# A change to a kernel

A Trainium2 kernel in Tile for eight cores. Each change is traced through the code before it is run; then its result is given, and at the end why.

## The inputs

From the reference program:

~~~python
kernel_name = 'mk_xattn_seq_d2_seqx_r2_835238'
~~~

The reference program's inputs, by name, type and shape, before any split over the cores:

~~~text
x: bfloat16 [2, 2048, 512]
ctx_1024: bfloat16 [2, 77, 512]
L0_xattn_sa_wq: bfloat16 [512, 512]
L0_xattn_sa_wk: bfloat16 [512, 512]
L0_xattn_sa_wv: bfloat16 [512, 512]
L0_xattn_sa_wo: bfloat16 [512, 512]
L0_xattn_ca_wq: bfloat16 [512, 512]
L0_xattn_ca_wk: bfloat16 [512, 512]
L0_xattn_ca_wv: bfloat16 [512, 512]
L0_xattn_ca_wo: bfloat16 [512, 512]
L0_xattn_g_sa: bfloat16 [512]
L0_xattn_b_sa: bfloat16 [512]
L0_xattn_g_qca: bfloat16 [512]
L0_xattn_b_qca: bfloat16 [512]
L0_xattn_g_kca: bfloat16 [512]
L0_xattn_b_kca: bfloat16 [512]
L0_xattn_g_vca: bfloat16 [512]
L0_xattn_b_vca: bfloat16 [512]
L0_xattn_g_out: bfloat16 [512]
L0_xattn_b_out: bfloat16 [512]
L0_xattn_ffn_w1: bfloat16 [2048, 512]
L0_xattn_ffn_b1: bfloat16 [2048]
L0_xattn_ffn_w2: bfloat16 [512, 2048]
L0_xattn_ffn_b2: bfloat16 [512]
L1_xattn_W_qkv: bfloat16 [1536, 512]
L1_xattn_b_qkv: bfloat16 [1536]
L1_xattn_W_o: bfloat16 [512, 512]
L1_xattn_b_o: bfloat16 [512]
L1_xattn_ln_gamma: bfloat16 [512]
L1_xattn_ln_beta: bfloat16 [512]
~~~

## The kernel

This version passes the check below. Parts that the changes do not touch are left out, as marked.

~~~python
import math
import concourse.bass as bass
import concourse.tile as tile
from concourse import mybir
from concourse.masks import make_identity
BF = mybir.dt.bfloat16
F32 = mybir.dt.float32
HF = mybir.dt.float16
I32 = mybir.dt.int32
ACTF = mybir.ActivationFunctionType
ALU = mybir.AluOpType
ENG = mybir.EngineType
ALL = ("core_a", "core_b", "hbm")
SCALE = 1.0 / math.sqrt(32.0)
SHIFT_SA = 60.0
SHIFT_CA = 45.0
SHIFT_L1 = 0.0
EPS = 1e-5
NK = 77
R_MIN = math.exp(-75.0)
R_MAX = math.exp(62.0)
def input_shard_spec():
    d = {"x": (None, ALL, None)}
    for n in ("sa_wo", "ca_wq", "ca_wk", "ca_wv", "ca_wo", "ffn_w1", "ffn_w2"):
        d["L0_xattn_" + n] = (ALL, None)
    d["L1_xattn_W_o"] = (ALL, None)
    return d
def kernel(tc, ins, outs):
# ... lines 29 to 33 left out
    with ExitStack() as es:
        cst = es.enter_context(tc.tile_pool(name="cst", bufs=1))
        pst_stack = ExitStack()
        pst = pst_stack.enter_context(tc.tile_pool(name="pst", bufs=8, space=bass.MemoryType.PSUM))
        _n = [0]
        def C(shape, dt, name):
            return cst.tile(shape, dt, name=name)
        def S(shape, dt, name):
            return stp.tile(shape, dt, name=name)
        def bank():
            _n[0] += 1
            return pst.tile([128, 512], F32, name=f"bk{_n[0]}", tag="bk")
        def slot():
            _n[0] += 1
            return ps.tile([128, 1024], F32, name=f"sc{_n[0]}", tag="sc")
        def tlslot():
            _n[0] += 1
            return ptl.tile([128, 512], F32, name=f"tl{_n[0]}", tag="tl")
        def accslot():
            _n[0] += 1
            return pacc.tile([128, 512], F32, name=f"acc{_n[0]}", tag="acc")
        w_names = ["so", "cq", "co", "lq", "lo"]
        W = {n: C([128, 4, 512], HF, "W" + n) for n in w_names}
        W1 = C([128, 4, 2048], HF, "W1")
        W2 = C([128, 16, 512], HF, "W2")
        KV = [C([128, 8, 520], HF, f"KV{h}") for h in range(4)]
        KD = [nc.dram_tensor(f"kvd{h}", [128, 8, 520], HF) for h in range(4)]
        KCD = [nc.dram_tensor(f"kcd{l}", [8, 64, 2 * NK], HF) for l in range(2)]
        vca = [C([NK, 8, 2, 2, 33], HF, f"vca{l}") for l in range(2)]
        KE = [nc.dram_tensor(f"kve{h}", [128, 8, 520], HF) for h in range(4)]
        YF = [nc.dram_tensor(f"yf{i}", [8, 128, 512], BF) for i in range(4)]
        FL = C([1, 8, 64], F32, "FL")
        YD = [nc.dram_tensor(f"yd{i}", [8, 128, 512], BF) for i in range(3)]
        YS = [C([128, 8, 256], BF, f"YS{i}") for i in range(2)]
# ... lines 68 to 71 left out
        NS = 26
# ... lines 73 to 75 left out
        sem_i = [0]
        def allgather(pairs):
            s = cc.sems[sem_i[0]]
            sem_i[0] += 1
            tot = 0
            for dst, src, pat in pairs:
                tot += cc.remote_dma_broadcast_einops(dst, src, remote_sem=s, repeat=pat)
            cc.wait_inc(s, tot, acquire=[d for d, _, _ in pairs])
        stp2 = es.enter_context(tc.tile_pool(name="stp2", bufs=1))
        st_stack = ExitStack()
        stp = st_stack.enter_context(tc.tile_pool(name="stp", bufs=1))
        es.enter_context(tc.manual_schedule())
        def P2(shape, dt, name):
            return stp2.tile(shape, dt, name=name)
        q0 = C([128, 4, 512], HF, "q0")
        xt = S([128, 4, 512], BF, "xt")
        x = ins["x"]
        def load_x(b):
            nc.sync.dma_start(
                out=xt[:, 2 * b : 2 * b + 2, :], in_=x[b, :, :].rearrange("(t p) d -> p t d", p=128)
            )
        raw = {n: S([128, 4, 512], BF, "raw" + n) for n in ("sk", "sv", "sq")}
        def load_raw(n):
            nc.sync.dma_start(out=raw[n][:], in_=L0("sa_w" + n[1])[:, :].rearrange("(j p) d -> p j d", p=128))
# ... lines 100 to 109 left out
        ident = C([128, 128], BF, "ident")
        make_identity(nc, ident[:])
        identh = C([128, 128], HF, "identh")
# ... lines 113 to 115 left out
        KVs = [stp2.tile([128, 4, 520], HF, name=f"KVs{b}", tag=f"KVs{b}") for b in range(2)]
# ... lines 117 to 122 left out
        def bcast(pool, n, src, parts=128):
            t = pool.tile([parts, 512], BF, name="bc" + n)
            nc.sync.dma_start(out=t[:], in_=src.partition_broadcast(parts))
            return t
        def rstd(dst, var):
            nc.gpsimd.tensor_scalar(out=dst, in0=var, scalar1=EPS, scalar2=None, op0=ALU.add)
            nc.gpsimd.tensor_tensor(out=dst, in0=dst, in1=mhalf[0 : dst.shape[0], 0 : dst.shape[1]], op=ALU.pow)
        def psbf(t, n, dt=BF):
            return t[:].bitcast(dt)[:, 0:n]
        pwarm = bank()
        for i in range(10):
            nc.tensor.matmul(pwarm[:], lhsT=q0[:, 0, 0:128], rhs=zero, start=True, stop=True)
        gbsa = stp2.tile([128, 2, 512], BF, name="gbsa", tag="gz")
        for i, n in enumerate(("g_sa", "b_sa")):
            nc.sync.dma_start(out=gbsa[:, i, :], in_=L0(n)[:].partition_broadcast(128))
        ctx = P2([NK, 2, 512], BF, "ctx")
        nc.sync.dma_start(out=ctx[:], in_=ins["ctx_1024"].rearrange("b p d -> p b d"))
        off = 8
        PC = {}
# ... lines 142 to 150 left out
        nprow2 = off
        stk = {}
        PAIRS = [("ck", "cv"), ("so", "cq"), ("co", "lo"), ("lk", "lv"), ("lq", None)]
        LOFF = {"lq": 0, "lk": 512, "lv": 1024}
        pid = nc.sync.partition_id()
        for pr in PAIRS:
# ... lines 157 to 180 left out
        QT = C([128, 2, 4, 256], HF, "QT")
        Wt = {n: S([128, 4, 512], HF, "Wt" + n) for n in ("sk", "sv", "sq")}
        pcol1 = S([128, 8], F32, "pcol1")
        def trans_w(n):
            for g in range(2):
                p = bank()
                pv = psbf(p, 1024).rearrange("p (c o) -> p c o", c=2)
                for c in range(2):
                    for j in range(4):
                        nc.tensor.transpose(
                            pv[:, c, j * 128 : (j + 1) * 128],
                            raw[n][:, j, (2 * g + c) * 128 : (2 * g + c + 1) * 128], ident[:],
                        )
                evac("act" if g == 0 else "dve", Wt[n][:, 2 * g : 2 * g + 2, :], pv)
        def evac(eng, o, i):
            if eng == "act":
                nc.scalar.copy(out=o, in_=i)
            else:
                nc.vector.tensor_copy(out=o, in_=i)
        def ln_rows(b):
            st = stp.tile([128, 2, 6], F32, name=f"st{b}", tag="st", bufs=2)
            mv = stp.tile([128, 2, 2], F32, name=f"mv{b}", tag="mv", bufs=2)
            rs = stp.tile([128, 2], F32, name=f"rs{b}", tag="rs", bufs=2)
            z = stp.tile([128, 2, 512], HF, name=f"z{b}", tag="z0", bufs=2)
            for t in range(2):
                nc.vector.bn_stats(out=st[:, t, :], in_=xt[:, 2 * b + t, :])
                nc.vector.bn_aggr(out=mv[:, t, :], in_=st[:, t, :])
            rstd(rs[:], mv[:, :, 1])
            for t in range(2):
                nc.vector.tensor_scalar(
                    out=z[:, t, :], in0=xt[:, 2 * b + t, :], scalar1=mv[:, t, 0:1], scalar2=rs[:, t : t + 1],
                    op0=ALU.subtract, op1=ALU.mult,
                )
            return z
        def make_q0(b, z):
            for t in range(2):
                nc.vector.tensor_tensor(out=q0[:, 2 * b + t, :], in0=z[:, t, :], in1=gbsa[:, 0, :], op=ALU.mult)
                nc.vector.tensor_tensor(out=q0[:, 2 * b + t, :], in0=q0[:, 2 * b + t, :], in1=gbsa[:, 1, :], op=ALU.add)
        def trans_x(b, z):
            xn = stp.tile([128, 4, 256], HF, name=f"xn{b}", tag="xn", bufs=2)
            for g in range(2):
                p = bank()
                pv = psbf(p, 512, HF).rearrange("p (c r) -> p c r", c=2)
                for t in range(2):
                    for cc_ in range(2):
                        c = 2 * g + cc_
                        nc.tensor.transpose(
                            pv[:, cc_, t * 128 : (t + 1) * 128], z[:, t, c * 128 : (c + 1) * 128], identh[:]
                        )
                for cc_ in range(2):
                    c = 2 * g + cc_
                    if g == 0:
                        nc.scalar.activation(
                            out=xn[:, c, :], in_=pv[:, cc_, :], func=ACTF.Identity,
                            bias=pcol1[:, 4 + c : 5 + c], scale=pcol1[:, c : c + 1],
                        )
                    else:
                        nc.vector.tensor_scalar(
                            out=xn[:, c, :], in0=pv[:, cc_, :], scalar1=pcol1[:, c : c + 1],
                            scalar2=pcol1[:, 4 + c : 5 + c], op0=ALU.mult, op1=ALU.add,
                        )
            return xn
        def proj_t(w, xn, dst):
            for g in range(2):
                pk = bank()
                for hh in range(2):
                    hg = 2 * g + hh
                    for c in range(4):
                        nc.tensor.matmul(
                            pk[:, hh * 256 : (hh + 1) * 256], lhsT=Wt[w][:, c, hg * 128 : (hg + 1) * 128],
                            rhs=xn[:, c, :], start=(c == 0), stop=(c == 3),
                        )
                evac("act" if g == 0 else "dve", dst[:, 2 * g : 2 * g + 2, 0:256],
                     pk[:].rearrange("p (h k) -> p h k", h=2))
        def proj_v(b, xn):
            for t in range(2):
                pvv = bank()
                for c in range(4):
                    nc.tensor.matmul(
                        pvv[:], lhsT=xn[:, c, t * 128 : (t + 1) * 128], rhs=Wt["sv"][:, c, :],
                        start=(c == 0), stop=(c == 3),
                    )
                o = KVs[b][:, :, 256 + t * 132 : 256 + (t + 1) * 132].rearrange("p h (e d) -> p h e d", d=33)[:, :, :, 0:32]
                evac("act" if t == 0 else "dve", o, pvv[:].rearrange("p (h e d) -> p h e d", h=4, e=4))
        p = bank()
        nc.tensor.transpose(psbf(p, 8), prow1[0:8, :], ident[0:8, 0:8])
        nc.scalar.copy(out=pcol1[:], in_=psbf(p, 8))
        z_0 = ln_rows(0)
        trans_w("sk")
        xn_0 = trans_x(0, z_0)
        trans_w("sv")
        proj_t("sk", xn_0, KVs[0])
        proj_v(0, xn_0)
        for hg in range(4):
            allgather([(KV[hg][:], KVs[0][:, hg, :], "R p f -> S p R f")])
        z_1 = ln_rows(1)
        trans_w("sq")
        proj_t("sq", xn_0, QT[:, 0, :, :])
        xn_1 = trans_x(1, z_1)
        proj_t("sk", xn_1, KVs[1])
        proj_v(1, xn_1)
        proj_t("sq", xn_1, QT[:, 1, :, :])
        make_q0(0, z_0)
        make_q0(1, z_1)
        st_stack.close()
        pst_stack.close()
        ps = es.enter_context(tc.tile_pool(name="ps", bufs=3, space=bass.MemoryType.PSUM, reuse_waits="tile"))
        pacc = es.enter_context(tc.tile_pool(name="pacc", bufs=1, space=bass.MemoryType.PSUM, reuse_waits="tile"))
        ptl = es.enter_context(tc.tile_pool(name="ptl", bufs=1, space=bass.MemoryType.PSUM, reuse_waits="tile"))
        wk = es.enter_context(tc.tile_pool(name="at", bufs=1, reuse_waits="tile"))
        pcol = C([128, 64], F32, "pcol")
        kcT = [C([128, 4, 2, NK], HF, f"kcT{l}") for l in range(2)]
        zc_ = stp2.tile([128, 2, 512], HF, name="zc", tag="gz")
        zc = zc_[0:NK, :, :]
        zkT = P2([128, 4, 2, NK], HF, "zkT")
        zvT = P2([128, 4, 2, NK], HF, "zvT")
        cT = P2([128, 4, 2, NK], HF, "cT")
        W12s = stp2.tile([128, 4, 520], HF, name="W12s", tag="KVs0")
        W12v = W12s[:].rearrange("p a b -> p (a b)")
        W1s = W12v[:, 0:1024].rearrange("p (c o) -> p c o", c=4)
        W2s = W12v[:, 1024:2048].rearrange("p (c o) -> p c o", c=16)
        def col(n, i):
            o = PC[n][0] + i
            return pcol[:, o : o + 1]
# ... lines 305 to 308 left out
        SEM = 0.2
        def mm(o, lhsT, rhs, **kw):
            n = 1
            for d in rhs.shape[1:]:
                n *= d
            M.pe += max(n, 48) * lhsT.shape[0] / 128 / 1950
            nc.tensor.matmul(o, lhsT=lhsT, rhs=rhs, **kw)
        def tp(o, i, idt):
            M.pe += i.shape[1] / 1950
            nc.tensor.transpose(o, i, idt)
        def dve(dur, after=None):
            M.dve = max(M.dve, (M.pe if after is None else after) + SEM) + dur
            return M.dve
        bk = {"tl": [False, 0.0], 0: [False, 0.0], 1: [False, 0.0], 2: [False, 0.0]}
        slot_n = [0]
        endp = [False]
        def getp():
            kind = yield "ps"
            bk[kind][0] = True
            if kind == "tl":
                return tlslot(), kind
            slot_n[0] += 1
            return slot(), kind
        def rel(kind, at=None):
            bk[kind][0] = False
            bk[kind][1] = (M.dve if at is None else at) + SEM
        kvw = {}
        def prep_kv(l):
            w = kvw[l]
            src_k, src_v = (zkT, zvT) if l == 0 else (cT, cT)
            kl = P2([64, 2, NK], HF, f"kl{l}")
            vl = P2([NK, 2, 2, 33], HF, f"vl{l}")
            ks = P2([64, 2, 1], F32, f"ks{l}")
            nc.gpsimd.memset(vl[:, :, :, 32:33], 1.0)
            p, ph = yield from getp()
            pv = p[0:64, 0 : 2 * NK].rearrange("p (b k) -> p b k", b=2)
            for c in range(4):
                mm(pv, w[:, c, 0:64], src_k[:, c, :, :], start=(c == 0), stop=(c == 3))
            nc.vector.reduce_sum(ks[:, :, 0], pv, axis=mybir.AxisListType.X)
            nc.vector.tensor_scalar(out=ks[:], in0=ks[:], scalar1=-1.0 / NK, scalar2=None, op0=ALU.mult)
            nc.vector.tensor_tensor(out=kl[:], in0=pv, in1=ks[:].to_broadcast([64, 2, NK]), op=ALU.add)
            rel(ph, dve(1.2))
            allgather([(KCD[l][:, :, :], kl[:].rearrange("p b k -> p (b k)"), "R p f -> S R p f")])
            nc.sync.dma_start(
                out=kcT[l][:].rearrange("p h b k -> p h (b k)"),
                in_=KCD[l][:, :, :].rearrange("(h two) p f -> (two p) h f", two=2),
            )
            yield None
            p, ph = yield from getp()
            for b in range(2):
                for c in range(4):
                    mm(
                        p[0:NK, b * 64 : (b + 1) * 64], src_v[:, c, b, :], w[:, c, 64:128],
                        start=(c == 0), stop=(c == 3),
                    )
            pvv = p[0:NK, 0:128].rearrange("p (b h d) -> p b h d", b=2, d=32)
            if l == 0:
                nc.vector.tensor_copy(out=vl[:, :, :, 0:32], in_=pvv)
            else:
                for b in range(2):
                    nc.vector.tensor_tensor(
                        out=vl[:, b, :, 0:32], in0=pvv[:, b], in1=bbv[:].rearrange("p (h d) -> p h d", d=32), op=ALU.add
                    )
            rel(ph, dve(0.5))
            allgather([
                (vca[l][:].rearrange("p r b h d -> p r (b h d)"), vl[:].rearrange("p b h d -> p (b h d)"), "R p f -> S p R f")
            ])
            yield None
        def prep():
            p, ph = yield from getp()
            tp(psbf(p, nprow2), prow2[0:nprow2, :], ident[0:nprow2, 0:nprow2])
            nc.vector.tensor_copy(out=pcol[:, 0:nprow2], in_=psbf(p, nprow2))
            stc = P2([NK, 2, 6], F32, "stc")
            mvc = P2([NK, 2, 2], F32, "mvc")
            rsc = P2([NK, 2], F32, "rsc")
            for b in range(2):
                nc.vector.bn_stats(out=stc[:, b, :], in_=ctx[:, b, :])
                nc.vector.bn_aggr(out=mvc[:, b, :], in_=stc[:, b, :])
            rstd(rsc[:], mvc[:, :, 1])
            for b in range(2):
                nc.vector.tensor_scalar(
                    out=zc[:, b, :], in0=ctx[:, b, :], scalar1=mvc[:, b, 0:1], scalar2=rsc[:, b : b + 1],
                    op0=ALU.subtract, op1=ALU.mult,
                )
            rel(ph, dve(4.0))
            yield None
            def prep_pair(pr):
                t = stk[pr]
                p, ph = yield from getp()
                n = 128 if pr[1] else 64
                pv = psbf(p, 512).rearrange("p (c o) -> p c o", c=4)[:, :, 0:n]
                for c in range(4):
                    tp(pv[:, c, :], t[0:n, c * 128 : (c + 1) * 128], ident[0:n, 0:n])
                s = P2([128, 4, n], HF, "snd" + pr[0])
                nc.vector.tensor_copy(out=s[:], in_=pv)
                rel(ph, dve(0.6))
                if pr[0] in ("ck", "lk"):
                    kvw[0 if pr[0] == "ck" else 1] = s
                    return
                allgather([
                    (W[m][:].rearrange("p c (r o) -> p c r o", r=8), s[:, :, 64 * i : 64 * i + 64], "R p c o -> S p c R o")
                    for i, m in enumerate(pr) if m
                ])
            yield from prep_pair(PAIRS[0])
            for src, which in ((zc, 0), (ctx, 1)):
                p, ph = yield from getp()
                pv = psbf(p, 640, HF if which == 0 else BF).rearrange("p (c b k) -> p c b k", c=4, b=2)
                for b in range(2):
                    for c in range(4):
                        tp(
                            pv[:, c, b, 0:NK], src[:, b, c * 128 : (c + 1) * 128], (identh if which == 0 else ident)[0:NK, 0:NK]
                        )
                yield None
                if which == 0:
                    for c in range(4):
                        for dst, g, bb in ((zkT, "g_kca", "b_kca"), (zvT, "g_vca", "b_vca")):
                            nc.vector.tensor_scalar(
                                out=dst[:, c, :, :], in0=pv[:, c, :, 0:NK], scalar1=col(g, c), scalar2=col(bb, c),
                                op0=ALU.mult, op1=ALU.add,
                            )
                        dve(0.5)
                else:
                    for b in range(2):
                        nc.vector.tensor_copy(out=cT[:, :, b, :], in_=pv[:, :, b, 0:NK])
                    dve(0.8)
                rel(ph)
                yield None
            yield from prep_kv(0)
            yield from prep_pair(PAIRS[1])
            yield from prep_pair(PAIRS[2])
            p, ph = yield from getp()
            pv = psbf(p, 1024).rearrange("p (c o) -> p c o", c=4)
            for c in range(4):
                for t in range(2):
                    tp(pv[:, c, t * 128 : (t + 1) * 128], w1l[:, t, c * 128 : (c + 1) * 128], ident[:])
            nc.vector.tensor_copy(out=W1s, in_=pv)
            w1v = W1[:].rearrange("p c (r o) -> p c r o", r=8)
            allgather([(w1v[:, c : c + 2], W1s[:, c : c + 2, :], "R p c o -> S p c R o") for c in (0, 2)])
            rel(ph, dve(1.1))
            yield None
            p, ph = yield from getp()
            pv = psbf(p, 1024).rearrange("p (c o) -> p c o", c=16)
            for c in range(16):
                tp(pv[:, c, :], w2l[:, c * 128 : (c + 1) * 128], ident[0:64, 0:64])
            nc.vector.tensor_copy(out=W2s, in_=pv)
            w2v = W2[:].rearrange("p c (r o) -> p c r o", r=8)
            allgather([(w2v[:, i : i + 8], W2s[:, i : i + 8, :], "R p c o -> S p c R o") for i in (0, 8)])
            rel(ph, dve(1.1))
            yield None
            for pr in PAIRS[3:]:
                yield from prep_pair(pr)
            allgather([(KD[hg][:, :, :], KVs[1][:, hg, :], "R p f -> S p R f") for hg in range(4)])
            yield from prep_kv(1)
        r_all = C([128, 4, 48], F32, "r_all")
        On = [C([128, 512], HF, f"On{i}") for i in range(4)]
        def slots_free():
            x, y_ = bk[slot_n[0] % 3], bk[(slot_n[0] + 1) % 3]
            return 1e9 if x[0] or y_[0] else max(x[1], y_[1])
        def exp_time():
            k = slot_n[0] % 3
            slot_n[0] += 1
            M.act = max(M.act, M.pe + SEM) + 0.91
            bk[k][1] = M.act + SEM
            return M.act + SEM
        def emit_scores(qb, hg, j):
# ... lines 474 to 485 left out
        def emit_exp(sl):
            pts = []
            for s in sl:
                _n[0] += 1
                pt = wk.tile([128, 1024], BF, name=f"pt{_n[0]}", tag="pt", bufs=4)
                nc.scalar.activation(out=pt[:], in_=s[:], func=ACTF.Exp, bias=-SHIFT_SA, scale=SCALE)
                pts.append(pt)
            return pts
        def norm(dst, acc, nh, r):
            v = acc[:, 0 : nh * 33].rearrange("p (h d) -> p h d", d=33)
            nc.vector.reciprocal(out=r, in_=v[:, :, 32])
            nc.vector.tensor_tensor(
                out=dst.rearrange("p (h d) -> p h d", d=32), in0=v[:, :, 0:32],
                in1=r.unsqueeze(2).to_broadcast([128, nh, 32]), op=ALU.mult,
            )
        def tail_bufs(par):
            mk = lambda shape, dt, n: wk.tile(shape, dt, name=f"t{par}{n}")
            if par == 0:
                r = [mk([128, 512], F32, f"r{i}")[:] for i in range(2)]
                f = mk([128, 16, 128], HF, "f")[:]
            else:
                kv1 = stp2.tile([128, 1040], F32, name="t1r", tag="KVs1")
                r = [kv1[:, 0:512], kv1[:, 512:1024]]
                f = stp2.tile([128, 2080], HF, name="t1f", tag="KVs0")[:, 0:2048].rearrange("p (a b) -> p a b", a=16)
            return {
                "dT": [mk([128, 4, 128], HF, f"dT{i}")[:] for i in range(2)],
                "z": [mk([128, 512], HF, f"z{i}")[:] for i in range(2)],
                "r": r, "q1": [mk([128, 512], HF, "q1")[:]], "q2b": [mk([128, 512], F32, "q2b")[:]],
                "qT": [mk([128, 4, 128], HF, "qT")[:]], "f": [f],
                "x1": [mk([128, 512], HF, "x1")[:]], "oc": [mk([128, 512], HF, "oc")[:]],
                "ptc": [mk([NK, 1024], BF, f"ptc{i}")[:] for i in range(2)], "y": [mk([128, 512], BF, "y")[:]],
            }
        nfin = [0]
        ones = C([128, 64], F32, "ones")
        nc.vector.memset(ones[:], 1.0)
        flag = C([1, 1], I32, "flag")
        def flags():
            t1 = wk.tile([128, 192], F32, name="chk1")
            t2 = wk.tile([128, 1], F32, name="chk2")
# ... lines 525 to 535 left out
        def flag_value():
            f1 = wk.tile([1, 1], F32, name="flmax")
            nc.vector.tensor_reduce(
                out=f1[:], in_=FL[:].rearrange("p r f -> p (r f)"), axis=mybir.AxisListType.X, op=ALU.max
            )
            nc.vector.tensor_copy(out=flag[:], in_=f1[:])
            return nc.values_load(flag[0:1, 0:1], min_val=0, max_val=128)
        def slow_path():
            for qb in (2, 3, 0, 1):
                b, t = divmod(qb, 2)
                if qb == 0:
                    for hg in range(4):
                        nc.sync.dma_start(out=KV[hg][:], in_=KE[hg][:, :, :])
                for hg in range(4):
                    acc = accslot()
                    for h in range(4):
                        hs = slice(32 * h, 32 * h + 32)
                        sl = [slot(), slot()]
                        for i in range(4):
                            nc.tensor.matmul(
                                sl[i // 2][:, (i % 2) * 512 : (i % 2 + 1) * 512],
                                lhsT=QT[hs, b, hg, t * 128 : (t + 1) * 128], rhs=KV[hg][hs, 2 * i : 2 * i + 2, 0:256],
                                start=True, stop=True,
                            )
                        m = wk.tile([128, 2], F32, name=f"sm{qb}{hg}{h}", tag="sm", bufs=2)
                        nm = wk.tile([128, 1], F32, name=f"snm{qb}{hg}{h}", tag="snm", bufs=2)
                        for i in range(2):
                            nc.vector.reduce_max(m[:, i : i + 1], sl[i][:], axis=mybir.AxisListType.X)
                        nc.vector.reduce_max(nm[:], m[:], axis=mybir.AxisListType.X)
                        nc.vector.tensor_scalar(out=nm[:], in0=nm[:], scalar1=-SCALE, scalar2=None, op0=ALU.mult)
                        for i in range(2):
                            pq = wk.tile([128, 1024], BF, name=f"pq{qb}{hg}{h}{i}", tag="pt", bufs=4)
                            nc.scalar.activation(out=pq[:], in_=sl[i][:], func=ACTF.Exp, bias=nm[:, 0:1], scale=SCALE)
                            pT = wk.tile([128, 1024], BF, name=f"pT{qb}{hg}{h}{i}", tag="pt", bufs=4)
                            pp = tlslot()
                            for k in range(8):
                                nc.tensor.transpose(
                                    psbf(pp, 1024)[:, k * 128 : (k + 1) * 128], pq[:, k * 128 : (k + 1) * 128], ident[:]
                                )
                            nc.vector.tensor_copy(out=pT[:], in_=psbf(pp, 1024))
                            for k in range(8):
                                R, half = 4 * i + k // 2, k % 2
                                nc.tensor.matmul(
                                    acc[:, h * 33 : (h + 1) * 33], lhsT=pT[:, k * 128 : (k + 1) * 128],
                                    rhs=KV[hg][:, R, 256 + half * 132 + h * 33 : 256 + half * 132 + (h + 1) * 33],
                                    start=(h == 0 and i == 0 and k == 0), stop=(i == 1 and k == 7), skip_group_check=True,
                                )
                    rr = wk.tile([128, 4], F32, name=f"srr{qb}{hg}", tag="srr", bufs=2)
                    norm(On[qb][:, hg * 128 : (hg + 1) * 128], acc, 4, rr[:])
                endp[0] = False
                g, w = tail(qb, False, True), None
                try:
                    while True:
                        w = g.send("tl" if w == "ps" else None)
                except StopIteration:
                    pass
        tb = {}
        par_ = [0]
        def tail(qb, last, slow=False):
            b = qb // 2
            par = 0 if slow else qb % 2
            if par not in tb:
                tb[par] = tail_bufs(par)
            B = tb[par]
            rot = {}
            class V:
                def __init__(self, ap):
                    self.ap = ap
                def __getitem__(self, k):
                    return self.ap[k] if k != slice(None) else self.ap
            def T(shape, dt, name, bufs=1):
                rot[name] = rot.get(name, -1) + 1
                return V(B[name][rot[name] % len(B[name])])
            def Ts(shape, dt, name, bufs=2):
                _n[0] += 1
                return wk.tile(shape, dt, name=f"{name}_{_n[0]}", tag=f"{name}{par}", bufs=bufs)
            def transposes(src, affine=None):
                d = T([128, 4, 128], HF, "dT", 2)
                multi = endp[0]
                for g in range(2 if multi else 1):
                    cs = range(2 * g, 2 * g + 2) if multi else range(4)
                    p, ph = yield from getp()
                    pv = psbf(p, 512, HF).rearrange("p (c q) -> p c q", c=4)
                    for c in cs:
                        tp(pv[:, c, :], src[:, c * 128 : (c + 1) * 128], identh[:])
                    act = multi and g == 1
                    for c in cs if affine else cs[0:1]:
                        if affine is None:
                            evac("act" if act else "dve", d[:, cs[0] : cs[-1] + 1, :], pv[:, cs[0] : cs[-1] + 1, :])
                        elif act:
                            nc.scalar.activation(
                                out=d[:, c, :], in_=pv[:, c, :], func=ACTF.Identity,
                                scale=col(affine[0], c), bias=col(affine[1], c),
                            )
                        else:
                            nc.vector.tensor_scalar(
                                out=d[:, c, :], in0=pv[:, c, :], scalar1=col(affine[0], c), scalar2=col(affine[1], c),
                                op0=ALU.mult, op1=ALU.add,
                            )
                    if act:
                        M.act = max(M.act, M.pe + SEM) + 0.5
                        rel(ph, M.act)
                    else:
                        rel(ph, dve((0.35 if affine is None else 1.05) / (2 if multi else 1)))
                yield (max(M.dve, M.act) if multi else M.dve) + SEM
                return d
            def stats(r):
                st = Ts([128, 6], F32, "tst", 2)
                mv = Ts([128, 2], F32, "tmv", 2)
                rs = Ts([128, 1], F32, "trs", 2)
                nc.vector.bn_stats(out=st[:], in_=r)
                nc.vector.bn_aggr(out=mv[:], in_=st[:])
                rstd(rs[:], mv[:, 1:2])
                M.pool = max(M.pool, dve(0.85) + SEM) + 0.95
                return mv, rs
            def normalize(r, mv, rs):
                z = T([128, 512], HF, "z", 2)
                nc.vector.tensor_scalar(
                    out=z[:], in0=r, scalar1=mv[:, 0:1], scalar2=rs[:, 0:1], op0=ALU.subtract, op1=ALU.mult
                )
                dve(0.46, M.pool)
                return z
            def proj_out(oT, w, resid):
                p, ph = yield from getp()
                for c in range(4):
                    mm(p[:, 0:512], oT[:, c, :], w[:, c, :], start=(c == 0), stop=(c == 3))
                    if c < 3:
                        yield None
                r = T([128, 512], F32, "r", 2)
                nc.vector.tensor_tensor(out=r[:], in0=p[:, 0:512], in1=resid, op=ALU.add)
                rel(ph, dve(0.6))
                return r
            def qproj(xT, w, bias):
                d = T([128, 4, 128], HF, "qT")
                multi = endp[0]
                for g in range(2 if multi else 1):
                    hs = range(2 * g, 2 * g + 2) if multi else range(4)
                    p, ph = yield from getp()
                    pv = p[:, 0:512].rearrange("p (h q) -> p h q", h=4)
                    for hg in hs:
                        for c in range(4):
                            mm(
                                pv[:, hg, :], w[:, c, hg * 128 : (hg + 1) * 128], xT[:, c, :],
                                start=(c == 0), stop=(c == 3),
                            )
                        if hg < hs[-1]:
                            yield None
                    sl_ = slice(hs[0], hs[-1] + 1)
                    act = multi and g == 1 and bias is None
                    if bias is None:
                        evac("act" if act else "dve", d[:, sl_, :], pv[:, sl_, :])
                    else:
                        o = PC[bias][0]
                        nc.vector.tensor_tensor(
                            out=d[:, sl_, :], in0=pv[:, sl_, :],
                            in1=pcol[:, o + hs[0] : o + hs[-1] + 1].unsqueeze(2).to_broadcast([128, len(hs), 128]), op=ALU.add,
                        )
                    if act:
                        M.act = max(M.act, M.pe + SEM) + 0.3
                        rel(ph, M.act)
                    else:
                        rel(ph, dve(0.33 if multi else 0.6))
                yield (max(M.dve, M.act) if multi else M.dve) + SEM
                return d
            def cattn(l, qT, roff, shift):
                yield "slots"
                sl = [slot(), slot()]
                for hg in range(4):
                    for r in range(4):
                        mm(
                            sl[r // 2][0:NK, (r % 2) * 512 + hg * 128 : (r % 2) * 512 + (hg + 1) * 128],
                            kcT[l][32 * r : 32 * r + 32, hg, b, :], qT[32 * r : 32 * r + 32, hg, :],
                            start=True, stop=True,
                        )
                pts = []
                for s in sl:
                    pt = T([NK, 1024], BF, "ptc", 2)
                    nc.scalar.activation(out=pt[:], in_=s[0:NK, :], func=ACTF.Exp, bias=-shift, scale=SCALE)
                    pts.append(pt)
                tr = [exp_time() for _ in sl]
                yield tr[0]
                o = T([128, 512], HF, "oc")
                ov = o[:].rearrange("p (g r d) -> p g r d", g=4, r=4)
                for g in range(2):
                    p, ph = yield from getp()
                    for i in range(8):
                        hg, r = i // 2, 2 * g + i % 2
                        mm(
                            p[:, i * 33 : (i + 1) * 33],
                            pts[g][:, (r % 2) * 512 + hg * 128 : (r % 2) * 512 + (hg + 1) * 128],
                            vca[l][:, (4 * hg + r) // 2, b, r % 2, :], start=(i == 0), stop=True, skip_group_check=True,
                        )
                    v = p[:, 0:264].rearrange("p (h d) -> p h d", d=33)
                    r_ = r_all[:, qb, roff + g * 8 : roff + g * 8 + 8]
                    nc.vector.reciprocal(out=r_, in_=v[:, :, 32])
                    nc.vector.tensor_tensor(
                        out=ov[:, :, 2 * g : 2 * g + 2, :],
                        in0=p[:, 0:264].rearrange("p (h r d) -> p h r d", r=2, d=33)[:, :, :, 0:32],
                        in1=r_.rearrange("p (h r) -> p h r", r=2).unsqueeze(3).to_broadcast([128, 4, 2, 32]), op=ALU.mult,
                    )
                    rel(ph, dve(0.6))
                    yield max(M.dve + SEM, tr[1])
                return o
            def cattn_max(l, qT, roff, shift):
# ... lines 740 to 742 left out
                for g in range(2):
# ... lines 744 to 754 left out
                    pb = wk.tile([128, 1024], BF, name=f"pb{l}{g}{qb}", tag="pt", bufs=4)
# ... lines 756 to 832 left out
            for m in range(16):
                mm(p[:, 0:512], f[:, m, :], W2[:, m, :], start=(m == 0), stop=(m == 15))
                if m < 15:
                    yield None
            x1 = T([128, 512], HF, "x1")
            nc.vector.tensor_tensor(out=x1[:], in0=p[:, 0:512], in1=q2b[:], op=ALU.add)
            rel(ph, dve(0.6))
            x1b = T([128, 512], F32, "q2b")
            nc.gpsimd.tensor_tensor(out=x1b[:], in0=x1[:], in1=bbo[:], op=ALU.add)
            yield M.dve + SEM
            xT = yield from transposes(x1)
            qT = yield from qproj(xT, W["lq"], "bq")
            o = yield from cattn(1, qT, 32, SHIFT_L1)
            nfin[0] += 1
            if nfin[0] == 4:
# ... lines 848 to 867 left out
            else:
                for i in range(2):
                    h_ = slice(256 * i, 256 * i + 256)
                    allgather([(YS[i][:], y[:, h_], "R p f -> S p R f")])
                for i in range(2):
                    h_ = slice(256 * i, 256 * i + 256)
                    (nc.sync if i == 0 else nc.scalar).dma_start(out=ov[:, :, h_], in_=YS[i][:])
        quads = [(qb, hg, j) for qb in range(4) for hg in range(4) for j in range(4)]
        tails = [(prep(), None)]
        gens = []
        NACT = 2
        accs = {}
        pend = []
        fillable = [False]
        nexp = [0]
        def fill(until):
            while fillable[0] and M.pe + 0.14 < until:
                mm(accs[0][:, 256:512], zt[:, 0:128], zt[:], start=False, stop=True, skip_group_check=True)
            M.pe = max(M.pe, until)
        def ready(g, i):
            w = g[1]
            if w is None:
                return 0.0
            if w == "slots":
                return slots_free()
            if w == "ps":
                return min(bank_free())[0]
            if isinstance(w, tuple):
                return 0.0 if i >= w[1] else 1e9
            return w
        def bank_free():
            ks = ["tl"] + ([slot_n[0] % 3] if endp[0] else [])
            return [(1e9 if bk[k][0] else bk[k][1], n, k) for n, k in enumerate(ks)]
        def tails_ready(i):
            while tails and len(gens) < NACT and all(tails[0][1] != g[2] for g in gens):
                t_ = tails.pop(0)
                gens.append([t_[0], None, t_[1]])
            return [(ready(g, i), g) for g in gens]
        def tail_step(g):
            try:
                g[1] = g[0].send(min(bank_free())[2] if g[1] == "ps" else None)
            except StopIteration:
                gens.remove(g)
        def pv_piece():
            (qb, hg, j), pts, hh, hl, _, qi = pend.pop(0)
# ... lines 913 to 916 left out
            for k in range(4):
                R, half = 2 * j + k // 2, k % 2
                mm(
                    acc[:, h * 33 : (h + 1) * 33],
                    pts[hh][:, hl * 512 + k * 128 : hl * 512 + (k + 1) * 128],
                    KV[hg][:, R, 256 + half * 132 + h * 33 : 256 + half * 132 + (h + 1) * 33],
                    start=(j == 0 and k == 0 and h == 0), stop=(j == 3 and k == 3), skip_group_check=True,
                )
            fillable[0] = not (j == 3 and h == 3)
            if j == 3 and h == 3:
                norm(On[qb][:, hg * 128 : (hg + 1) * 128], acc, 4, r_all[:, qb, hg * 4 : hg * 4 + 4])
                dve(0.45)
                if hg == 3:
                    tails.append((tail(qb, qb == 3), qb % 2))
                if qb == 0:
                    nc.sync.dma_start(out=KE[hg][:, :, :], in_=KV[hg][:])
                if qb == 1:
                    nc.sync.dma_start(out=KV[hg][:], in_=KD[hg][:, :, :])
        i = 0
        while i < len(quads) or pend:
            endp[0] = i == len(quads)
            tr = tails_ready(i)
            sf = slots_free()
            ok = i < len(quads) and not (pend and pend[0][5] <= i - 2)
# ... lines 941 to 958 left out
            else:
                c = [r_ for r_, g in tr]
                if ok:
                    c.append(sf)
                if pend:
                    c.append(pend[0][4])
                fill(min(c))
        fillable[0] = False
        endp[0] = True
        while True:
            tr = tails_ready(1000)
            if not tr:
                break
            r_, g = min(tr, key=lambda v: max(v[0], M.pe))
            M.pe = max(M.pe, r_)
            tail_step(g)
        v = flag_value()
        with tc.If(v > 0):
            slow_path()
~~~

## The check

Each version is built for the chip and then run in the instruction-level simulator with its race detector on. The run must end, and the outputs must be finite and agree with the reference within bounds. A version can fail by a data race, a semaphore race, a deadlock, NaN or inf, wrong values, a read of memory that it has not written, or a refusal by the build. The simulator fills memory that was never written with NaN and refuses most reads of bytes that still belong to an earlier tile. Tile gives a tile its slot at its first write; tiles of one tag take their slots in the order in which the code first writes them, while other ready work may be reordered; a deadlock over slots is found when the kernel is built.

## Change 1, to the kernel above

~~~diff
--- before.py
+++ after.py
@@ -82,8 +82,7 @@
                 tot += cc.remote_dma_broadcast_einops(dst, src, remote_sem=s, repeat=pat)
             cc.wait_inc(s, tot, acquire=[d for d, _, _ in pairs])
         stp2 = es.enter_context(tc.tile_pool(name="stp2", bufs=1))
-        st_stack = ExitStack()
-        stp = st_stack.enter_context(tc.tile_pool(name="stp", bufs=1))
+        stp = es.enter_context(tc.tile_pool(name="stp", bufs=1))
         es.enter_context(tc.manual_schedule())
         def P2(shape, dt, name):
             return stp2.tile(shape, dt, name=name)
@@ -273,21 +272,14 @@
         proj_v(0, xn_0)
         for hg in range(4):
             allgather([(KV[hg][:], KVs[0][:, hg, :], "R p f -> S p R f")])
-        z_1 = ln_rows(1)
         trans_w("sq")
         proj_t("sq", xn_0, QT[:, 0, :, :])
-        xn_1 = trans_x(1, z_1)
-        proj_t("sk", xn_1, KVs[1])
-        proj_v(1, xn_1)
-        proj_t("sq", xn_1, QT[:, 1, :, :])
-        make_q0(0, z_0)
-        make_q0(1, z_1)
-        st_stack.close()
+        z_1 = ln_rows(1)
         pst_stack.close()
         ps = es.enter_context(tc.tile_pool(name="ps", bufs=3, space=bass.MemoryType.PSUM, reuse_waits="tile"))
         pacc = es.enter_context(tc.tile_pool(name="pacc", bufs=1, space=bass.MemoryType.PSUM, reuse_waits="tile"))
         ptl = es.enter_context(tc.tile_pool(name="ptl", bufs=1, space=bass.MemoryType.PSUM, reuse_waits="tile"))
-        wk = es.enter_context(tc.tile_pool(name="at", bufs=1, reuse_waits="tile"))
+        wk = es.enter_context(tc.tile_pool(name="at", bufs=1))
         pcol = C([128, 64], F32, "pcol")
         kcT = [C([128, 4, 2, NK], HF, f"kcT{l}") for l in range(2)]
         zc_ = stp2.tile([128, 2, 512], HF, name="zc", tag="gz")
@@ -375,9 +367,6 @@
             ])
             yield None
         def prep():
-            p, ph = yield from getp()
-            tp(psbf(p, nprow2), prow2[0:nprow2, :], ident[0:nprow2, 0:nprow2])
-            nc.vector.tensor_copy(out=pcol[:, 0:nprow2], in_=psbf(p, nprow2))
             stc = P2([NK, 2, 6], F32, "stc")
             mvc = P2([NK, 2, 2], F32, "mvc")
             rsc = P2([NK, 2], F32, "rsc")
@@ -385,12 +374,11 @@
                 nc.vector.bn_stats(out=stc[:, b, :], in_=ctx[:, b, :])
                 nc.vector.bn_aggr(out=mvc[:, b, :], in_=stc[:, b, :])
             rstd(rsc[:], mvc[:, :, 1])
-            for b in range(2):
-                nc.vector.tensor_scalar(
-                    out=zc[:, b, :], in0=ctx[:, b, :], scalar1=mvc[:, b, 0:1], scalar2=rsc[:, b : b + 1],
-                    op0=ALU.subtract, op1=ALU.mult,
-                )
-            rel(ph, dve(4.0))
+            dve(1.6)
+            p, ph = yield from getp()
+            tp(psbf(p, nprow2), prow2[0:nprow2, :], ident[0:nprow2, 0:nprow2])
+            nc.vector.tensor_copy(out=pcol[:, 0:nprow2], in_=psbf(p, nprow2))
+            rel(ph, dve(0.2))
             yield None
             def prep_pair(pr):
                 t = stk[pr]
@@ -409,7 +397,14 @@
                     (W[m][:].rearrange("p c (r o) -> p c r o", r=8), s[:, :, 64 * i : 64 * i + 64], "R p c o -> S p c R o")
                     for i, m in enumerate(pr) if m
                 ])
-            yield from prep_pair(PAIRS[0])
+            yield from prep_pair(PAIRS[1])
+            yield from prep_pair(PAIRS[2])
+            for b in range(2):
+                nc.vector.tensor_scalar(
+                    out=zc[:, b, :], in0=ctx[:, b, :], scalar1=mvc[:, b, 0:1], scalar2=rsc[:, b : b + 1],
+                    op0=ALU.subtract, op1=ALU.mult,
+                )
+            dve(0.8)
             for src, which in ((zc, 0), (ctx, 1)):
                 p, ph = yield from getp()
                 pv = psbf(p, 640, HF if which == 0 else BF).rearrange("p (c b k) -> p c b k", c=4, b=2)
@@ -433,9 +428,8 @@
                     dve(0.8)
                 rel(ph)
                 yield None
+            yield from prep_pair(PAIRS[0])
             yield from prep_kv(0)
-            yield from prep_pair(PAIRS[1])
-            yield from prep_pair(PAIRS[2])
             p, ph = yield from getp()
             pv = psbf(p, 1024).rearrange("p (c o) -> p c o", c=4)
             for c in range(4):
@@ -455,10 +449,61 @@
             allgather([(w2v[:, i : i + 8], W2s[:, i : i + 8, :], "R p c o -> S p c R o") for i in (0, 8)])
             rel(ph, dve(1.1))
             yield None
-            for pr in PAIRS[3:]:
-                yield from prep_pair(pr)
+            yield from own_1()
+            yield from prep_pair(PAIRS[4])
+            yield from prep_pair(PAIRS[3])
+            yield from prep_kv(1)
             allgather([(KD[hg][:, :, :], KVs[1][:, hg, :], "R p f -> S p R f") for hg in range(4)])
-            yield from prep_kv(1)
+            make_q0(0, z_0)
+            make_q0(1, z_1)
+            dve(3.2)
+        def own_1():
+            xn = stp.tile([128, 4, 256], HF, name="xn1", tag="xn", bufs=2)
+            for g in range(2):
+                p, ph = yield from getp()
+                pv = psbf(p, 512, HF).rearrange("p (c r) -> p c r", c=2)
+                for t in range(2):
+                    for cc_ in range(2):
+                        c = 2 * g + cc_
+                        tp(pv[:, cc_, t * 128 : (t + 1) * 128], z_1[:, t, c * 128 : (c + 1) * 128], identh[:])
+                for cc_ in range(2):
+                    c = 2 * g + cc_
+                    nc.vector.tensor_scalar(
+                        out=xn[:, c, :], in0=pv[:, cc_, :], scalar1=pcol1[:, c : c + 1],
+                        scalar2=pcol1[:, 4 + c : 5 + c], op0=ALU.mult, op1=ALU.add,
+                    )
+                rel(ph, dve(0.75))
+                yield None
+            yield M.dve + SEM
+            def kq(w, dst):
+                for g in range(2):
+                    p, ph = yield from getp()
+                    for hh in range(2):
+                        for c in range(4):
+                            mm(
+                                p[:, hh * 256 : (hh + 1) * 256], Wt[w][:, c, (2 * g + hh) * 128 : (2 * g + hh + 1) * 128],
+                                xn[:, c, :], start=(c == 0), stop=(c == 3),
+                            )
+                            if c == 1:
+                                yield None
+                        yield None
+                    evac("dve", dst[:, 2 * g : 2 * g + 2, 0:256], p[:, 0:512].rearrange("p (h k) -> p h k", h=2))
+                    rel(ph, dve(0.6))
+                    yield None
+            yield from kq("sk", KVs[1])
+            for t in range(2):
+                p, ph = yield from getp()
+                for c in range(4):
+                    mm(
+                        p[:, 0:512], xn[:, c, t * 128 : (t + 1) * 128], Wt["sv"][:, c, :],
+                        start=(c == 0), stop=(c == 3),
+                    )
+                    yield None
+                o = KVs[1][:, :, 256 + t * 132 : 256 + (t + 1) * 132].rearrange("p h (e d) -> p h e d", d=33)[:, :, :, 0:32]
+                evac("dve", o, p[:, 0:512].rearrange("p (h e d) -> p h e d", h=4, e=4))
+                rel(ph, dve(0.6))
+                yield None
+            yield from kq("sq", QT[:, 1, :, :])
         r_all = C([128, 4, 48], F32, "r_all")
         On = [C([128, 512], HF, f"On{i}") for i in range(4)]
         def slots_free():
@@ -499,21 +544,43 @@
                 in1=r.unsqueeze(2).to_broadcast([128, nh, 32]), op=ALU.mult,
             )
         def tail_bufs(par):
-            mk = lambda shape, dt, n: wk.tile(shape, dt, name=f"t{par}{n}")
+            def on(pool, tag, n, dt, bufs=1):
+                _n[0] += 1
+                return pool.tile([128, n], dt, name=f"tb{par}{tag}{_n[0]}", tag=tag, bufs=bufs)
+            def split(t, n):
+                w = t.shape[1] // n
+                return [t[:, i * w : (i + 1) * w] for i in range(n)]
             if par == 0:
-                r = [mk([128, 512], F32, f"r{i}")[:] for i in range(2)]
-                f = mk([128, 16, 128], HF, "f")[:]
+                f = on(stp, "rawsq", 2048, HF)[:]
+                r = split(on(stp, "rawsk", 1024, F32), 2)
+                ptc = split(on(stp, "rawsv", 2048, BF), 2)
+                dz = split(on(stp, "Wtsk", 2048, HF), 4)
+                ox = split(on(stp, "Wtsv", 2048, HF), 4)
+                q2b = on(stp, "xn", 512, F32, 2)[:]
+                y = wk.tile([128, 512], BF, name="ty0")[:]
+            elif par == 1:
+                f = on(stp2, "KVs0", 2080, HF)[:, 0:2048]
+                r = split(on(stp2, "KVs1", 1040, F32), 1)[0]
+                r = [r[:, 0:512], r[:, 512:1024]]
+                ptc = split(on(stp, "Wtsq", 2048, BF), 2)
+                dz = split(on(stp, "xt", 2048, HF), 4)
+                ox = split(on(stp, "z0", 1024, HF, 2), 2) + split(on(stp, "z0", 1024, HF, 2), 2)
+                q2b = on(stp, "xn", 512, F32, 2)[:]
+                y = wk.tile([128, 512], BF, name="ty1")[:]
             else:
-                kv1 = stp2.tile([128, 1040], F32, name="t1r", tag="KVs1")
-                r = [kv1[:, 0:512], kv1[:, 512:1024]]
-                f = stp2.tile([128, 2080], HF, name="t1f", tag="KVs0")[:, 0:2048].rearrange("p (a b) -> p a b", a=16)
+                v0, v1, v2 = [KV[i][:].rearrange("p r f -> p (r f)") for i in range(3)]
+                f = v0[:, 0:2048]
+                r = [v0[:, 2048 + 1024 * i : 3072 + 1024 * i].bitcast(F32) for i in range(2)]
+                ptc = [v1[:, 1024 * i : 1024 * i + 1024].bitcast(BF) for i in range(2)]
+                q2b = v1[:, 2048:3072].bitcast(F32)
+                dz = [v2[:, 512 * i : 512 * i + 512] for i in range(4)]
+                ox = [v2[:, 2048 + 512 * i : 2560 + 512 * i] for i in range(4)]
+                y = v1[:, 3072:3584].bitcast(BF)
+            q3 = lambda a_: a_.rearrange("p (h q) -> p h q", h=4)
             return {
-                "dT": [mk([128, 4, 128], HF, f"dT{i}")[:] for i in range(2)],
-                "z": [mk([128, 512], HF, f"z{i}")[:] for i in range(2)],
-                "r": r, "q1": [mk([128, 512], HF, "q1")[:]], "q2b": [mk([128, 512], F32, "q2b")[:]],
-                "qT": [mk([128, 4, 128], HF, "qT")[:]], "f": [f],
-                "x1": [mk([128, 512], HF, "x1")[:]], "oc": [mk([128, 512], HF, "oc")[:]],
-                "ptc": [mk([NK, 1024], BF, f"ptc{i}")[:] for i in range(2)], "y": [mk([128, 512], BF, "y")[:]],
+                "dT": [q3(dz[0]), q3(dz[1])], "z": dz[2:4], "r": r, "q1": [ox[0]], "q2b": [q2b], "qT": [q3(ox[1])],
+                "f": [f.rearrange("p (a b) -> p a b", a=16)], "x1": [ox[2]], "oc": [ox[3]],
+                "ptc": [t[0:NK, :] for t in ptc], "y": [y],
             }
         nfin = [0]
         ones = C([128, 64], F32, "ones")
@@ -543,9 +610,9 @@
         def slow_path():
             for qb in (2, 3, 0, 1):
                 b, t = divmod(qb, 2)
-                if qb == 0:
+                if t == 0:
                     for hg in range(4):
-                        nc.sync.dma_start(out=KV[hg][:], in_=KE[hg][:, :, :])
+                        nc.sync.dma_start(out=KV[hg][:], in_=(KD if b else KE)[hg][:, :, :])
                 for hg in range(4):
                     acc = accslot()
                     for h in range(4):
@@ -593,7 +660,7 @@
         par_ = [0]
         def tail(qb, last, slow=False):
             b = qb // 2
-            par = 0 if slow else qb % 2
+            par = 0 if slow else (0, 1, 0, 2)[qb]
             if par not in tb:
                 tb[par] = tail_bufs(par)
             B = tb[par]
@@ -875,7 +942,7 @@
         quads = [(qb, hg, j) for qb in range(4) for hg in range(4) for j in range(4)]
         tails = [(prep(), None)]
         gens = []
-        NACT = 2
+        NACT = [2]
         accs = {}
         pend = []
         fillable = [False]
@@ -899,7 +966,9 @@
             ks = ["tl"] + ([slot_n[0] % 3] if endp[0] else [])
             return [(1e9 if bk[k][0] else bk[k][1], n, k) for n, k in enumerate(ks)]
         def tails_ready(i):
-            while tails and len(gens) < NACT and all(tails[0][1] != g[2] for g in gens):
+            if i == len(quads):
+                NACT[0] = 3
+            while tails and len(gens) < NACT[0] and all(tails[0][1] != g[2] for g in gens):
                 t_ = tails.pop(0)
                 gens.append([t_[0], None, t_[1]])
             return [(ready(g, i), g) for g in gens]
@@ -927,7 +996,7 @@
                 norm(On[qb][:, hg * 128 : (hg + 1) * 128], acc, 4, r_all[:, qb, hg * 4 : hg * 4 + 4])
                 dve(0.45)
                 if hg == 3:
-                    tails.append((tail(qb, qb == 3), qb % 2))
+                    tails.append((tail(qb, qb == 3), (0, 1, 0, 2)[qb]))
                 if qb == 0:
                     nc.sync.dma_start(out=KE[hg][:, :, :], in_=KV[hg][:])
                 if qb == 1:
@@ -965,13 +1034,16 @@
                 fill(min(c))
         fillable[0] = False
         endp[0] = True
+        NACT[0] = 3
         while True:
             tr = tails_ready(1000)
             if not tr:
                 break
-            r_, g = min(tr, key=lambda v: max(v[0], M.pe))
-            M.pe = max(M.pe, r_)
-            tail_step(g)
+            now = [g for r_, g in tr if r_ <= M.pe]
+            if now:
+                tail_step(now[-1])
+            else:
+                M.pe = min(r_ for r_, g in tr)
         v = flag_value()
         with tc.If(v > 0):
             slow_path()
~~~

### Trace

1. The hunks in order.
 - `stp` joins `es` and stays open (raw*, Wt*, xt, z0, xn).
 - Startup loses `trans_x(1)`, the batch-1 projections and both `make_q0` calls; `ln_rows(1)` moves after `proj_t("sq")`.
 - `wk` loses `reuse_waits`.
 - `prep` delays its writes of `zc` (tag gz) and runs pairs 1 and 2 first.
 - `prep` ends with `own_1`, pairs 4 and 3, `prep_kv(1)`, the KD allgather, then `make_q0(0, z_0)` and `make_q0(1, z_1)`.
 - `own_1` is new (tag xn, banks from `getp`).
 - `tail_bufs` takes slots from old tags, or views of KV[0..2] for par 2.
 - `slow_path` reloads KV from KD or KE when t == 0.
 - Tail keys become (0, 1, 0, 2), `NACT` a list rising to 3, and the drain loop picks differently.

2. Space. Does keeping `stp` open overflow? stp holds xt 4096 B, raw 3 x 4096, Wt 3 x 4096, z0 2 x 2048 and xn 2 x 2048 = 36864 B, plus small tiles. The old tail tiles in `wk` were about 23 KiB for par 0 and 15 KiB for par 1. These go, and two y tiles of 1 KiB come in. Growth is about zero, so no sum is needed.

3. Sizes of the reused slots. `on(stp, "rawsq", 2048, HF)` is 4096 B, as is raw. `on(stp2, "KVs1", 1040, F32)` is 4160 B, against 4*520*2 = 4160. z0 with 1024 HF is 2048 B, and xn with 512 F32 is 2048 B. `split` gives 512 columns for dz and ox and 1024 for ptc. Par 2: `v0[:, 2048:4096]` gives two 1024-HF pieces, each 512 F32, inside 4160 columns. v1 ends at 3584 and v2 at 4096. All fit.

4. Par 2 scratch in KV. Does tail 3 overwrite KV before its readers? `tails.append((tail(qb, qb == 3), ...))` comes in the last `pv_piece`, after its matmuls, so every read of KV[0..2] was issued earlier and the write is tracked against it. The slow path then reloads KV from KD at qb 2 and from KE at qb 0, before its matmuls. That closes it.

5. Banks with three generators. A holder of a bank (`bk[kind][0] = True`) yields only None or finishes its piece, and None is ready at 0.0, so `now` is never empty while a bank is held. `slots_free` returns 1e9 for held slots. `M.pe = min(...)` thus jumps to a finite time. No model stall here.

6. `own_1` operands. PE reads `Wt[w]` and `xn` (both HF) and writes 512 F32 columns, one bank; z_1 was written by `ln_rows(1)`. Transposes write HF views, as in `trans_x`. DVE reads PSUM and writes SBUF. Legal. xn1 takes the second xn slot, with xn_0 in the first.

7. Tag gz. `gbsa = stp2.tile([128, 2, 512], BF, name="gbsa", tag="gz")` and `zc_ = stp2.tile([128, 2, 512], HF, name="zc", tag="gz")` stand unchanged, and `stp2` has `bufs=1`. One 2048-byte slot serves both tiles. Before the change `make_q0(0, z_0)` and `make_q0(1, z_1)` read `gbsa[:, 0, :]` and `gbsa[:, 1, :]` at startup, before any write of zc, so gbsa was finished when zc needed the slot. Where does the last read lie now?

8. Order in `prep` after the change: statistics, pcol, pairs 1 and 2, then `nc.vector.tensor_scalar(out=zc[:, b, :], ...)` for b = 0, the first write of zc. Far later, after `prep_kv(1)` and the KD allgather, comes `make_q0(0, z_0)`: `nc.vector.tensor_tensor(out=q0[:, 2 * b + t, :], in0=z[:, t, :], in1=gbsa[:, 0, :], op=ALU.mult)`. Its eight instructions are the last readers of gbsa, two for each of four row blocks.

9. Could zc take another slot? The tag has one. Could gbsa be released early? A tile's release depends on all its accessors, and `make_q0` is one. So zc's first write waits for the release of gbsa, which waits for `make_q0` at the end of the same generator.

10. Could `make_q0` run ahead of the zc write? Both are VectorE instructions, and `tc.manual_schedule()` is entered over this code. It makes each engine issue its instructions in the written order, so a zc write held at the head of VectorE's queue holds `make_q0` behind it. Even apart from the queue, is there a data cycle? `make_q0` needs z_0, z_1 and gbsa, none made from zc, so only the order closes the cycle. The emission order is fixed: one generator emits both, the zc write many yields earlier. Left-out lines 941-958 choose among generators but cannot reorder the inside of `prep`. The cycle holds on every interleaving.

11. The other reading is that the slot is handed over without the wait, in which case `make_q0` would read bytes that now belong to zc and be refused. The release rule speaks for the wait, so the slot cycle found at build is the likelier form.

12. Remaining places. Tail 0 takes `Wtsk` and `Wtsv`, which `own_1` still reads. If tail 0 first writes dT before `own_1` has issued its `Wt["sk"]` matmuls, a second slot cycle of the same kind arises. Pacing depends on lines left out (756-832, 941-958), so this stays possible only. Likewise `KV[hg] <- KD[hg]` at qb 1 needs the KD allgather issued before it; that too depends on pacing. z0's slots are reused by par 1 only, whose tail starts after quad 31.

13. Weighing. The gz cycle is certain on every schedule: one slot, new tile first written ahead of the old tile's last reads on the same engine, whose order `tc.manual_schedule()` fixes. The others are pace-dependent. The forecast is a deadlock over slots found when the kernel is built; a refused read of gbsa bytes is the lesser alternative.

Verdict before the run: it deadlocks (chance of passing: 4 in 100).

### Result

The version deadlocked.

~~~text
concourse.bass_interp.DeadlockException: Deadlock detected!
Tile zc_399 (needed by I-541, InstTensorScalarPtr from kernel.py::403) is waiting for a slot of tag 'gz' of pool 'stp2' (bufs=1); all of that tag's slots are held by gbsa_167.
If the tiles on a line above must be live at the same time, raise bufs= for their tag or give some of them another tag.
Core 0, ins I-542, InstTensorScalarPtr from kernel.py::403 deadlocked waiting for instruction I-541, InstTensorScalarPtr from kernel.py::403 to start in instruction I-542
Core 0, ins I-587, InstMatmult from kernel.py::310 deadlocked waiting for instruction I-541, InstTensorScalarPtr from kernel.py::403 to complete in instruction I-587
Core 0, ins I-588, InstMatmult from kernel.py::310 deadlocked waiting for instruction I-541, InstTensorScalarPtr from kernel.py::403 to complete in instruction I-588
Core 0, ins I-588, InstMatmult from kernel.py::310 deadlocked waiting for instruction I-587, InstMatmult from kernel.py::310 to start in instruction I-588
Core 0, ins I-589, InstMatmult from kernel.py::310 deadlocked waiting for instruction I-587, InstMatmult from kernel.py::310 to start in instruction I-589
Core 0, ins I-590, InstMatmult from kernel.py::310 deadlocked waiting for instruction I-588, In
~~~

## Trying a fix

Steps 7 to 10 found it: I-541, the zc write at line 403, needs the gz slot held by gbsa_167, whose last readers, make_q0, follow on VectorE. I-542 and matmuls I-587 to I-589 wait behind; the message is cut there. With the one gz slot kept, make_q0 must precede zc; KD's gather sits similarly late.

~~~diff
--- before.py
+++ after.py
@@ -400,4 +400,7 @@
             yield from prep_pair(PAIRS[1])
             yield from prep_pair(PAIRS[2])
+            make_q0(0, z_0)
+            make_q0(1, z_1)
+            dve(3.2)
             for b in range(2):
                 nc.vector.tensor_scalar(
@@ -454,8 +457,4 @@
             yield from prep_pair(PAIRS[3])
             yield from prep_kv(1)
-            allgather([(KD[hg][:, :, :], KVs[1][:, hg, :], "R p f -> S p R f") for hg in range(4)])
-            make_q0(0, z_0)
-            make_q0(1, z_1)
-            dve(3.2)
         def own_1():
             xn = stp.tile([128, 4, 256], HF, name="xn1", tag="xn", bufs=2)
@@ -504,4 +503,5 @@
                 rel(ph, dve(0.6))
                 yield None
+            allgather([(KD[hg][:, :, :], KVs[1][:, hg, :], "R p f -> S p R f") for hg in range(4)])
             yield from kq("sq", QT[:, 1, :, :])
         r_all = C([128, 4, 48], F32, "r_all")
~~~

Both make_q0 calls now read gbsa before zc is first written, so the one gz slot passes on without extra space. Their inputs z_0 and z_1 exist already. The KD gather follows the last write of KVs[1] and precedes the QT projection. The risk is pacing: 3.2 modelled units come before own_1, and tail 0 may claim Wtsk or Wtsv too early, or the KD reload may still precede its gather. Left-out lines decide that. Chance of passing: 62 in 100.

The patched version passed the check.

The run confirms that the patched order builds and passes, though it was not run on a chip. The patch cures the fault: `gbsa` is read before `zc` is written, in the same slot. It gives up the place of `make_q0` at the end of `prep`, but keeps it out of startup. The KD gather's move rests on a guess at left-out pacing lines, and no run tested it alone.

## Why change 1 failed

The rule that decides is that a tag with `bufs=1` has one slot, as the pool's declaration and the message give, and that the slot is freed only after every access to the tile that holds it. Before the change both `make_q0` calls stood at startup, ahead of `prep`, so `gbsa` was finished before `zc` was first written.

On a chip. The build stops while the instructions are being ordered, so no program exists and nothing reaches a chip.

The trace in hindsight. The forecast was right, by the real cause: steps 7 to 10 decided it, with the one-slot tag and `make_q0` moved behind the zc write.

Step 8 is false where it says "Its eight instructions are the last readers of gbsa, two for each of four row blocks": the call quoted there, `make_q0(0, z_0)`, emits four; eight is the total of both calls.

Step 11's doubt is settled: the slot is waited for, not handed over. Step 12's pacing doubts did not come true in the patched version, whose order differs; for the order of change 1 they stay open, as they rest on left-out lines.

To carry over. When a change under `tc.manual_schedule()` moves the last reads of a tile later, check every later tile of the same tag where that tag has `bufs=1`: on the same engine, its first write must still come after those reads in the order the code issues them.
